# A change to a kernel

A Trainium2 kernel in Tile for eight cores. Each change is traced through the code before it is run; then its result is given, and at the end why.

## The inputs

From the reference program:

~~~python
kernel_name = 'mk_adj_resnorm_d2_adj_r2_be95af'
~~~

The reference program's inputs, by name, type and shape, before any split over the cores:

~~~text
x: bfloat16 [64, 128, 384]
adj: bfloat16 [64, 128, 128]
L0_gnn_W_left: bfloat16 [2, 384, 384]
L0_gnn_W_right: bfloat16 [2, 384, 384]
L0_gnn_W_lin: bfloat16 [2, 384, 384]
L0_gnn_b_lin: bfloat16 [2, 384]
L0_gnn_ln_a: bfloat16 [2, 384]
L0_gnn_ln_b: bfloat16 [2, 384]
L1_gnn_Wq: bfloat16 [384, 384]
L1_gnn_Wk: bfloat16 [384, 384]
L1_gnn_Wv: bfloat16 [384, 384]
L1_gnn_bv: bfloat16 [384]
L1_gnn_Wo: bfloat16 [384, 384]
L1_gnn_bo: bfloat16 [384]
~~~

## The kernel

This version passes the check below.

~~~python
import math
from contextlib import ExitStack
from concourse import mybir
import concourse.tile as tile
from concourse.libnrt import PhysicalAddress, get_dma_mask_from_physical, logical_to_physical_core_id
BF = mybir.dt.bfloat16
F32 = mybir.dt.float32
AF = mybir.ActivationFunctionType
OP = mybir.AluOpType
CORES = ("core_a", "core_b", "hbm")
H = 384
NB = 8
SIZES = (1, 1, 1, 1, 1, 1, 1, 1)
NS = len(SIZES)
FIRST = [sum(SIZES[:s]) for s in range(NS)]
TEMPER_INV = float(1.0 / (384.0 ** 0.5))
SCALE = float(384.0 ** -0.5)
BESSEL = float((384.0 / 383.0) ** 0.5)
LOGK = -22.0
KS = float(math.exp(LOGK))
LAT = {"PE": 197.0, "ACT": 155.0, "DVE": 135.0, "POOL": 85.0, "SP": 0.0}
STAGGER = 4000.000000
BANKS = {"b": 8}
BIAS = {"DVE": 200.000000, "POOL": 300.000000}
def input_shard_spec():
    return {"x": (CORES, None, None), "adj": (CORES, None, None)}
class Task:
    __slots__ = ("eng", "fn", "deps", "acq", "rel", "s", "succ", "cp", "ndep", "ready", "idx")
    def __init__(self, eng, fn, deps, acq, rel, s, ready, idx):
        self.eng, self.fn, self.acq, self.rel, self.s, self.ready, self.idx = eng, fn, acq, rel, s, ready, idx
        self.deps = [d for d in deps if d is not None]
        self.succ, self.cp, self.ndep = [], 0.0, len(self.deps)
        for d in self.deps:
            d.succ.append(self)
class Plan:
    def __init__(self):
        self.tasks = []
    def add(self, eng, fn, deps=(), acq=None, rel=None, s=0, ready=0.0):
        t = Task(eng if isinstance(eng, dict) else dict([eng]), fn, deps, acq, rel, s, ready, len(self.tasks))
        self.tasks.append(t)
        return t
    def run(self):
        for t in reversed(self.tasks):
            t.cp = min(t.eng.values()) + max([d.cp for d in t.succ], default=0.0) + max(LAT[e] for e in t.eng)
        free = {}
        slots = {k: [0.0] * n for k, n in BANKS.items()}
        pending = [t for t in self.tasks if t.ndep == 0]
        left = len(self.tasks)
        while left:
            best = None
            for t in pending:
                ready = t.ready
                if t.acq:
                    have = sorted(slots[t.acq[0]])
                    if len(have) < t.acq[1]:
                        continue
                    ready = max(ready, have[t.acq[1] - 1])
                e, d = min(t.eng.items(), key=lambda q: max(ready, free.get(q[0], 0.0)) + q[1] + BIAS.get(q[0], 0.0))
                st = max([ready] + list(free.values())) if e == "ALL" else max(ready, free.get(e, 0.0))
                key = (st, -(t.cp - t.s), t.idx)
                if best is None or key < best[0]:
                    best = (key, t, e, st, d)
            assert best is not None, "the banks are all held"
            _, t, e, st, d = best
            pending.remove(t)
            left -= 1
            if t.acq:
                have = sorted(slots[t.acq[0]])
                slots[t.acq[0]] = have[t.acq[1]:]
            end = st + d
            if e == "ALL":
                for g in ("PE", "ACT", "DVE", "POOL"):
                    free[g] = end
            else:
                free[e] = end
            if t.rel:
                slots[t.rel[0]] += [end + LAT[e]] * t.rel[1]
            if t.fn is not None:
                t.fn(e)
            for c in t.succ:
                c.ndep -= 1
                c.ready = max(c.ready, end + (LAT[e] if e != "PE" or "PE" not in c.eng else 0.0))
                if c.ndep == 0:
                    pending.append(c)
        return max(free.values())
def mm(n, k=1):
    return k * (0.515 * n + 3.0)
def act(n, ptr=0, sb=False):
    return 0.833 * n + (92.0 if sb else 50.0) + 93.0 * ptr
def dve(n, x=1.0):
    return 1.04 * n / x + 65.0
def kernel(tc: tile.TileContext, ins: dict, outs: list) -> None:
    nc = tc.nc
    out = outs[0]
    V, S, G, PE = nc.vector, nc.scalar, nc.gpsimd, nc.tensor
    plan = Plan()
    add = plan.add
    with ExitStack() as es:
        cst = es.enter_context(tc.sbuf_pool(name="cst", bufs=1))
        big = es.enter_context(tc.sbuf_pool(name="big", bufs=1))
        wk = es.enter_context(tc.sbuf_pool(name="wk", bufs=4))
        sm = es.enter_context(tc.sbuf_pool(name="sm", bufs=8))
        ps = es.enter_context(tc.psum_pool(name="ps", bufs=8))
        def bank(shape, dt=F32):
            return ps.tile(shape, dt, name="bk", tag="b", bufs=8)
        x_sb = cst.tile([128, NB, H], BF, name="x_sb")
        adj_sb = cst.tile([128, NB, 128], BF, name="adj_sb")
        w = {}
        at = {}
        xin = ins["x"].rearrange("b p f -> p b f")
        ain = ins["adj"].rearrange("b p f -> p b f")
        clock = [1280.0]
        def arrive(key, busy):
            clock[0] += busy
            at[key] = clock[0] + 1000.0
        def span(s):
            return slice(FIRST[s], FIRST[s] + SIZES[s])
        def load_w(key, src, eng):
            w[key] = cst.tile([128, 3, H], BF, name="w_" + key)
            eng.dma_start(out=w[key][:], in_=src.rearrange("(c p) h -> p c h", p=128))
            arrive(key, 880)
        def load_bc(key, src, eng):
            w[key] = cst.tile([128, H], BF, name="w_" + key)
            eng.dma_start(out=w[key][:], in_=src.rearrange("(o f) -> o f", o=1).broadcast_to([128, H]))
            arrive(key, 380)
        def load_col(key, dst, src):
            nc.sync.dma_start(out=dst, in_=src.rearrange("(c p) -> p c", p=128), allow_slow_non_contiguous=True)
            arrive(key, 280)
        def load_x(s, eng):
            eng.dma_start(out=x_sb[:, span(s)], in_=xin[:, span(s)])
            arrive("x%d" % s, 295 * SIZES[s])
        def per_stream(name, shape):
            return [big.tile(shape(SIZES[s]), BF, name="%s%d" % (name, s)) for s in range(NS)]
        hl = per_stream("hl", lambda g: [128, g, H + 1])
        vv = per_stream("vv", lambda g: [128, g, 12, 33])
        hT = per_stream("hT", lambda g: [128, 3, g * 128])
        gT = per_stream("gT", lambda g: [128, 3, 2, g * 128])
        qk = per_stream("qk", lambda g: [128, 3, 2, g * 128])
        adjT = per_stream("adjT", lambda g: [128, g, 128])
        M2 = per_stream("M2", lambda g: [128, g, 2, 128])
        EA = per_stream("EA", lambda g: [128, g, 128])
        x1 = per_stream("x1", lambda g: [128, g, H])
        sends = per_stream("sd", lambda g: [128, g, H])
        wT = {}
        def load_wT(key, src):
            wT[key] = cst.tile([128, 3, H], BF, name="wT_" + key)
            nc.sync.dma_start_transpose(out=wT[key][:], in_=src[:, :])
            arrive("T" + key, 1250)
        def load_xT(s):
            nc.sync.dma_start_transpose(out=hT[s][:], in_=ins["x"][span(s)].rearrange("b p f -> (b p) f"))
            arrive("xT%d" % s, 400 * SIZES[s])
        def load_adjT(s):
            nc.sync.dma_start_transpose(out=adjT[s][:].rearrange("p b n -> p (b n)"), in_=ins["adj"][span(s)].rearrange("b p f -> (b p) f"))
            arrive("aT%d" % s, 150 + 125 * SIZES[s])
        abT = cst.tile([128, 2, 3], BF, name="abT")
        bvT = cst.tile([128, 3], BF, name="bvT")
        def load_adj(s):
            nc.sync.dma_start(out=adj_sb[:, span(s)], in_=ain[:, span(s)])
            arrive("adj%d" % s, 110 + 180 * SIZES[s])
            load_adjT(s)
        load_xT(0)
        load_w("L0", ins["L0_gnn_W_left"][0], nc.scalar)
        load_w("R0", ins["L0_gnn_W_right"][0], nc.scalar)
        load_adj(0)
        load_wT("N0", ins["L0_gnn_W_lin"][0])
        load_bc("bl0", ins["L0_gnn_b_lin"][0], nc.sync)
        load_xT(1)
        load_adj(1)
        load_col("aT", abT[:, 0], ins["L0_gnn_ln_a"][0])
        load_col("bT", abT[:, 1], ins["L0_gnn_ln_b"][0])
        load_w("L1", ins["L0_gnn_W_left"][1], nc.sync)
        load_xT(2)
        load_adj(2)
        load_w("R1", ins["L0_gnn_W_right"][1], nc.sync)
        load_wT("N1", ins["L0_gnn_W_lin"][1])
        for s in range(3, NS):
            load_xT(s)
            load_adj(s)
        load_bc("bl1", ins["L0_gnn_b_lin"][1], nc.sync)
        load_bc("a1", ins["L0_gnn_ln_a"][1], nc.sync)
        load_bc("b1", ins["L0_gnn_ln_b"][1], nc.sync)
        load_x(0, nc.sync)
        for k, n in (("q", "Wq"), ("k", "Wk"), ("v", "Wv"), ("o", "Wo")):
            load_wT(k, ins["L1_gnn_" + n])
        load_col("bv", bvT[:], ins["L1_gnn_bv"])
        load_bc("bo", ins["L1_gnn_bo"], nc.sync)
        for s in range(1, NS):
            load_x(s, nc.sync)
        ident = cst.tile([128, 128], BF, name="ident")
        G.memset(ident[:], 1.0)
        heat = bank([128, 128])
        for _ in range(30):
            PE.matmul(heat[:], lhsT=ident[:], rhs=ident[:], start=True, stop=True)
        G.affine_select(out=ident[:], in_=ident[:], compare_op=OP.is_equal, fill=0.0, base=0, pattern=[[-1, 128]], channel_multiplier=1)
        half = cst.tile([128, 2], F32, name="half")
        nhalf = cst.tile([128, 2], F32, name="nhalf")
        G.memset(half[:], 0.5)
        logk = cst.tile([128, 1], F32, name="logk")
        G.memset(logk[:], LOGK)
        G.memset(nhalf[:], -0.5)
        abF = cst.tile([128, 2, 3], F32, name="abF")
        for s in range(NS):
            G.memset(hl[s][:, :, H:H + 1], 1.0)
            G.memset(vv[s][:, :, :, 32:33], 1.0)
        def copy(e, o, i):
            if e == "ACT":
                S.copy(out=o, in_=i)
            elif e == "DVE":
                V.tensor_copy(out=o, in_=i)
            else:
                G.tensor_copy(out=o, in_=i)
        ab_t = add(("DVE", 70), lambda e: V.tensor_copy(out=abF[:], in_=abT[:]), ready=at["bT"])
        nb1 = cst.tile([128, H], BF, name="nb1")
        nb1_t = add(("DVE", 170), lambda e: V.tensor_scalar(out=nb1[:], in0=w["b1"][:], scalar1=-1.0, scalar2=None, op0=OP.mult), ready=at["b1"])
        bob = {}
        def bo_pe(e):
            rep = wk.tile([128, 3, 128], BF, name="rep", bufs=1)
            V.tensor_copy(out=rep[:], in_=bvT[:].rearrange("p (c o) -> p c o", o=1).broadcast_to([128, 3, 128]))
            bob["p"] = p = bank([128, H])
            for c in range(3):
                PE.matmul(p[:], lhsT=rep[:, c, :], rhs=wT["o"][:, c, :], start=(c == 0), stop=(c == 2))
        bo_p = add(("PE", mm(H, 3)), bo_pe, acq=("b", 1), ready=max(at["bo"], at["To"]))
        bo_t = add(("DVE", dve(H)), lambda e: V.tensor_tensor(out=w["bo"][:], in0=bob["p"][:], in1=w["bo"][:], op=OP.add), [bo_p], rel=("b", 1))
        def tok_transpose(s, src_fn, deps, evac, ready=0.0):
            box = {}
            def pe(e):
                box["t"] = t = bank([128, 3, SIZES[s] * 128], BF)
                for c in range(3):
                    for b in range(SIZES[s]):
                        PE.transpose(t[:, c, b * 128:(b + 1) * 128], src_fn(b, c), ident[:])
            p = add(("PE", mm(128, 3 * SIZES[s])), pe, deps, acq=("b", 1), s=FIRST[s] * STAGGER, ready=ready)
            return evac(box, p)
        def stream(s):
            GB = SIZES[s]
            TOK = GB * 128
            bs = range(GB)
            T = lambda eng, fn, deps=(), **k: add(eng, fn, deps, s=FIRST[s] * STAGGER, **k)
            ht = []
            htr = at["xT%d" % s]
            m0 = T(("POOL", 90 + 130 * GB), lambda e: G.affine_select(out=M2[s][:, :, 0, :], in_=adjT[s][:], compare_op=OP.is_ge, fill=0.0, base=0, pattern=[[0, GB], [-1, 128]], channel_multiplier=1), ready=at["aT%d" % s])
            m1 = T(("POOL", 90 + 130 * GB), lambda e: G.affine_select(out=M2[s][:, :, 1, :], in_=adj_sb[:, span(s), :], compare_op=OP.is_gt, fill=0.0, base=0, pattern=[[0, GB], [1, 128]], channel_multiplier=-1), ready=at["adj%d" % s])
            xb_t = [T(("POOL", 866), lambda e, b=b: G.tensor_tensor(out=x_sb[:, FIRST[s] + b, :], in0=x_sb[:, FIRST[s] + b, :], in1=w["b1"][:], op=OP.add), ready=max(at["b1"], at["x%d" % s])) for b in bs]
            for l in range(2):
                gt = []
                for hc in range(3):
                    box = {}
                    def g_pe(e, hc=hc, box=box, l=l):
                        box["p"] = p = bank([128, 2, TOK])
                        for side, key in enumerate(("L%d" % l, "R%d" % l)):
                            for oc in range(3):
                                PE.matmul(p[:, side], lhsT=w[key][:, oc, hc * 128:(hc + 1) * 128], rhs=hT[s][:, oc, :], start=(oc == 0), stop=(oc == 2))
                    p = T(("PE", mm(TOK, 6)), g_pe, ht, acq=("b", 1), ready=max(at["R%d" % l], htr))
                    gt.append(T({"ACT": act(2 * TOK), "DVE": dve(2 * TOK)}, lambda e, hc=hc, box=box: copy(e, gT[s][:, hc], box["p"][:]), [p], rel=("b", 1)))
                hlt = []
                for b in bs:
                    box = {}
                    def h_pe(e, b=b, box=box, l=l):
                        box["p"] = p = bank([128, H])
                        for hc in range(3):
                            PE.matmul(p[:], lhsT=hT[s][:, hc, b * 128:(b + 1) * 128], rhs=wT["N%d" % l][:, hc, :], start=(hc == 0), stop=(hc == 2))
                    p = T(("PE", mm(H, 3)), h_pe, ht, acq=("b", 1), ready=max(at["TN%d" % l], htr))
                    hlt.append(T(("DVE", dve(H)), lambda e, b=b, box=box, l=l: V.tensor_tensor(out=hl[s][:, b, 0:H], in0=box["p"][:], in1=w["bl%d" % l][:], op=OP.add), [p], rel=("b", 1), ready=at["bl%d" % l]))
                st = {}
                def u_pe(e, st=st):
                    st["u"] = up = bank([128, GB, 2, 128])
                    for b in bs:
                        for hc in range(3):
                            PE.matmul(up[:, b], lhsT=hT[s][:, hc, b * 128:(b + 1) * 128], rhs=gT[s][:, hc, :, b * 128:(b + 1) * 128], start=(hc == 0), stop=(hc == 2))
                def prod(e, st=st):
                    st["prod"] = t = wk.tile([128, GB, 2, 128], BF, name="prod")
                    V.tensor_tensor(out=t[:], in0=st["u"][:], in1=M2[s][:], op=OP.mult)
                def usum(e, st=st):
                    st["us"] = t = wk.tile([128, GB, 128], BF, name="us")
                    eng = V if e == "DVE" else G
                    eng.tensor_tensor(out=t[:], in0=st["prod"][:, :, 0, :], in1=st["prod"][:, :, 1, :], op=OP.add)
                def uexp(e, st=st):
                    st["ex"] = t = wk.tile([128, GB, 128], BF, name="ex")
                    S.activation(out=t[:], in_=st["us"][:], func=AF.Exp, scale=TEMPER_INV, bias=logk[:])
                def emul(e, st=st):
                    st["eT"] = t = wk.tile([128, GB, 128], BF, name="eT")
                    eng = V if e == "DVE" else G
                    eng.tensor_tensor(out=t[:], in0=st["ex"][:], in1=adjT[s][:], op=OP.mult)
                p = T(("PE", mm(256, 3 * GB)), u_pe, gt + ht, acq=("b", 1))
                p = T(("DVE", dve(2 * TOK)), prod, [p, m0, m1], rel=("b", 1))
                p = T({"DVE": dve(TOK, 2), "POOL": 90 + 2.08 * TOK}, usum, [p])
                p = T(("ACT", act(TOK, 1, True)), uexp, [p])
                et = T({"DVE": dve(TOK, 2), "POOL": 90 + 2.08 * TOK}, emul, [p])
                st["mv"], st["den"], st["c"], st["z"] = [None], [None], [None] * GB, [None] * GB
                ln = []
                for b in bs:
                    def c_pe(e, b=b, st=st):
                        st["c"][b] = c = bank([128, H + 1])
                        PE.matmul(c[:], lhsT=st["eT"][:, b, :], rhs=hl[s][:, b, :], start=True, stop=True)
                    def c_st(e, b=b, st=st):
                        if st["mv"][0] is None:
                            st["mv"][0] = sm.tile([128, GB, 2], F32, name="mv")
                            st["den"][0] = sm.tile([128, GB], F32, name="den")
                        c = st["c"][b]
                        q = sm.tile([128, 6], F32, name="st")
                        V.bn_stats(out=q[:], in_=c[:, 0:H])
                        V.bn_aggr(out=st["mv"][0][:, b, :], in_=q[:])
                        V.tensor_scalar(out=st["den"][0][:, b:b + 1], in0=c[:, H:H + 1], scalar1=1e-10 * KS, scalar2=1e-3, op0=OP.add, op1=OP.mult)
                    p = T(("PE", mm(H)), c_pe, [et, hlt[b]], acq=("b", 1))
                    ln.append(T(("DVE", 732), c_st, [p]))
                def powr(e, st=st):
                    st["sd"] = t = sm.tile([128, GB], F32, name="sdv")
                    G.tensor_tensor(out=t[:], in0=st["mv"][0][:, :, 1], in1=half[:, 0:GB], op=OP.pow)
                def small(e, st=st):
                    rr = sm.tile([128, GB], F32, name="rr")
                    V.scalar_tensor_tensor(out=rr[:], in0=st["sd"][:], scalar=BESSEL, in1=st["den"][0][:], op0=OP.mult, op1=OP.add)
                    st["r"] = r = sm.tile([128, GB], F32, name="r")
                    V.reciprocal(out=r[:], in_=rr[:])
                    st["nb"] = nb = sm.tile([128, GB], F32, name="nb")
                    V.scalar_tensor_tensor(out=nb[:], in0=st["mv"][0][:, :, 0], scalar=-1.0, in1=r[:], op0=OP.mult, op1=OP.mult)
                p = T(("POOL", 345 + 160 * GB), powr, ln)
                p = T(("DVE", 477), small, [p])
                zt = []
                for b in bs:
                    def zf(e, b=b, st=st):
                        st["z"][b] = z = wk.tile([128, H], BF, name="z", bufs=10)
                        if e == "ACT":
                            S.activation(out=z[:], in_=st["c"][b][:, 0:H], func=AF.Identity, scale=st["r"][:, b:b + 1], bias=st["nb"][:, b:b + 1])
                        else:
                            V.tensor_scalar(out=z[:], in0=st["c"][b][:, 0:H], scalar1=st["r"][:, b:b + 1], scalar2=st["nb"][:, b:b + 1], op0=OP.mult, op1=OP.add)
                    zt.append(T({"ACT": act(H, 2), "DVE": 585}, zf, [p], rel=("b", 1)))
                if l == 0:
                    def relu(box, p):
                        r = []
                        for c in range(3):
                            r.append(T(("ACT", act(TOK, 2)), lambda e, c=c: S.activation(out=hT[s][:, c, :], in_=box["t"][:, c, :], func=AF.Relu, scale=abF[:, 0, c:c + 1], bias=abF[:, 1, c:c + 1]), [p, ab_t], rel=("b", 1) if c == 2 else None))
                        return r
                    ht = tok_transpose(s, lambda b, c, st=st: st["z"][b][:, c * 128:(c + 1) * 128], zt, relu)
            xs = [x_sb[:, FIRST[s] + b, :] for b in bs]
            ea = T(("ACT", act(TOK, 0, True)), lambda e: S.activation(out=EA[s][:], in_=adjT[s][:], func=AF.Exp), ready=at["aT%d" % s])
            f = {"mv": [None]}
            ln = []
            for b in bs:
                z = lambda b=b, st=st: st["z"][b]
                def m1f(e, z=z):
                    (V if e == "DVE" else G).tensor_tensor(out=z()[:], in0=z()[:], in1=w["a1"][:], op=OP.mult)
                def a1f(e, z=z):
                    V.tensor_tensor(out=z()[:], in0=z()[:], in1=nb1[:], op=OP.max)
                def resid(e, z=z, b=b):
                    (V if e == "DVE" else G).tensor_tensor(out=xs[b], in0=z()[:], in1=xs[b], op=OP.add)
                def stats(e, b=b):
                    if f["mv"][0] is None:
                        f["mv"][0] = sm.tile([128, GB, 2], F32, name="mvx")
                    q = sm.tile([128, 6], F32, name="st")
                    V.bn_stats(out=q[:], in_=xs[b])
                    V.bn_aggr(out=f["mv"][0][:, b, :], in_=q[:])
                p = T({"DVE": dve(H, 2), "POOL": 866}, m1f, [zt[b]], ready=at["b1"])
                p = T(("DVE", dve(H, 2)), a1f, [p, nb1_t])
                p = T({"DVE": dve(H, 2), "POOL": 866}, resid, [p, xb_t[b]])
                ln.append(T(("DVE", 671), stats, [p]))
            def pw(e):
                f["r"] = r = sm.tile([128, GB], F32, name="rx")
                G.tensor_scalar(out=r[:], in0=f["mv"][0][:, :, 1], scalar1=1e-5, scalar2=None, op0=OP.add)
                G.tensor_tensor(out=r[:], in0=r[:], in1=nhalf[:, 0:GB], op=OP.pow)
            p = T(("POOL", 740 + 160 * GB), pw, ln)
            x1t = []
            for b in bs:
                x1t.append(T({"DVE": 290}, lambda e, b=b: (V if e == "DVE" else G).tensor_scalar(out=x1[s][:, b, :], in0=xs[b], scalar1=f["mv"][0][:, b, 0:1], scalar2=f["r"][:, b:b + 1], op0=OP.subtract, op1=OP.mult), [p]))
            trp = []
            def ev(box, p):
                trp.append(p)
                return [T({"DVE": dve(3 * TOK, 2), "ACT": act(3 * TOK)}, lambda e: copy(e, hT[s][:], box["t"][:]), [p], rel=("b", 1))]
            ht = tok_transpose(s, lambda b, c: x1[s][:, b, c * 128:(c + 1) * 128], x1t, ev)
            x1b = [T({"POOL": 866, "DVE": dve(H, 2)}, lambda e, b=b: (V if e == "DVE" else G).tensor_tensor(out=x1[s][:, b, :], in0=x1[s][:, b, :], in1=w["bo"][:], op=OP.add), [trp[0], bo_t]) for b in bs]
            qkt = []
            for c in range(3):
                box = {}
                def qk_pe(e, c=c, box=box):
                    box["p"] = p = bank([128, 2, TOK])
                    for i, key in enumerate("qk"):
                        for hc in range(3):
                            PE.matmul(p[:, i], lhsT=wT[key][:, hc, c * 128:(c + 1) * 128], rhs=hT[s][:, hc, :], start=(hc == 0), stop=(hc == 2))
                p = T(("PE", mm(TOK, 6)), qk_pe, ht, acq=("b", 1), ready=at["Tk"])
                qkt.append(T({"ACT": act(2 * TOK), "DVE": dve(2 * TOK)}, lambda e, c=c, box=box: copy(e, qk[s][:, c], box["p"][:]), [p], rel=("b", 1)))
            vt = []
            for b in bs:
                box = {}
                def v_pe(e, b=b, box=box):
                    box["p"] = p = bank([128, 12, 32])
                    for hc in range(3):
                        PE.matmul(p[:], lhsT=hT[s][:, hc, b * 128:(b + 1) * 128], rhs=wT["v"][:, hc, :], start=(hc == 0), stop=(hc == 2))
                p = T(("PE", mm(H, 3)), v_pe, ht, acq=("b", 1), ready=at["Tv"])
                vt.append(T({"ACT": act(H), "DVE": dve(H)}, lambda e, b=b, box=box: copy(e, vv[s][:, b, :, 0:32], box["p"][:]), [p], rel=("b", 1)))
            fin = [attn(s, b, qkt, vt[b], ea, x1b[b]) for b in bs]
            if s == 0:
                fin.append(T(("POOL", 100), lambda e: meet(), qkt))
            T(("SP", 100), lambda e: send(s), fin)
        def attn(s, b, qkt, vt, ea, x1b):
            T = lambda eng, fn, deps=(), **k: add(eng, fn, deps, s=(FIRST[s] + b) * STAGGER, **k)
            tk = slice(b * 128, (b + 1) * 128)
            d = {}
            def s_pe(e):
                d["banks"] = banks = [bank([128, 3, 128]) for _ in range(4)]
                for c in range(3):
                    for j in range(4):
                        pr = slice(32 * j, 32 * j + 32)
                        PE.matmul(banks[j][:, c, :], lhsT=qk[s][pr, c, 1, tk], rhs=qk[s][pr, c, 0, tk], start=True, stop=True)
            sp = T(("PE", 420), s_pe, qkt, acq=("b", 4))
            pt = []
            for j in range(4):
                def ex(e, j=j):
                    if "P" not in d:
                        d["P"] = wk.tile([128, 4, 3, 128], BF, name="P")
                    S.activation(out=d["P"][:, j], in_=d["banks"][j][:], func=AF.Exp, scale=SCALE)
                pt.append(T(("ACT", act(H)), ex, [sp], rel=("b", 1)))
            pmt = []
            for j in (0, 2):
                def pm(e, j=j):
                    Pf = d["P"][:, j:j + 2].rearrange("p j c n -> p (j c) n")
                    V.tensor_tensor(out=Pf, in0=Pf, in1=EA[s][:, b, :].rearrange("p (o n) -> p o n", o=1).broadcast_to([128, 6, 128]), op=OP.mult)
                pmt.append(T(("DVE", 467), pm, pt[j:j + 2] + [ea]))
            def pv(e):
                d["o"] = o = bank([128, 12, 33])
                for c in range(3):
                    for j in range(4):
                        h = c * 4 + j
                        PE.matmul(o[:, h, :], lhsT=d["P"][:, j, c, :], rhs=vv[s][:, b, h, :], start=True, stop=True)
            p = T(("PE", 310), pv, pmt + [vt], acq=("b", 1))
            def nrm(e):
                rs = sm.tile([128, 12, 1], F32, name="rs")
                V.reciprocal(out=rs[:], in_=d["o"][:, :, 32:33])
                d["on"] = o = wk.tile([128, 12, 32], BF, name="o")
                V.tensor_tensor(out=o[:], in0=d["o"][:, :, 0:32], in1=rs[:].broadcast_to([128, 12, 32]), op=OP.mult)
            p = T(("DVE", 736), nrm, [p], rel=("b", 1))
            def tr(e):
                d["t"] = t = bank([128, 3, 128], BF)
                of = d["on"][:].rearrange("p h d -> p (h d)")
                for c in range(3):
                    PE.transpose(t[:, c, :], of[:, c * 128:(c + 1) * 128], ident[:])
            p = T(("PE", mm(128, 3)), tr, [p], acq=("b", 1))
            def oc(e):
                d["oT"] = o = wk.tile([128, 3, 128], BF, name="oT")
                copy(e, o[:], d["t"][:])
            p = T({"DVE": dve(H, 2), "ACT": act(H)}, oc, [p], rel=("b", 1))
            def wo(e):
                d["y"] = y = bank([128, H])
                PE.matmul(y[:], lhsT=ident[:], rhs=x1[s][:, b, :], start=True, stop=False)
                for c in range(3):
                    PE.matmul(y[:], lhsT=d["oT"][:, c, :], rhs=wT["o"][:, c, :], start=False, stop=(c == 2))
            p = T(("PE", mm(H, 4)), wo, [p, x1b], acq=("b", 1))
            def st(e):
                d["mv"] = mv = sm.tile([128, 2], F32, name="mvy")
                q = sm.tile([128, 6], F32, name="st")
                V.bn_stats(out=q[:], in_=d["y"][:])
                V.bn_aggr(out=mv[:], in_=q[:])
            p = T(("DVE", 667), st, [p])
            def pw(e):
                d["r"] = r = sm.tile([128, 1], F32, name="ry")
                G.tensor_scalar(out=r[:], in0=d["mv"][:, 1:2], scalar1=1e-5, scalar2=None, op0=OP.add)
                G.tensor_tensor(out=r[:], in0=r[:], in1=nhalf[:, 0:1], op=OP.pow)
                d["nb"] = nb = sm.tile([128, 1], F32, name="nby")
                G.tensor_scalar(out=nb[:], in0=d["mv"][:, 0:1], scalar1=r[:], scalar2=-1.0, op0=OP.mult, op1=OP.mult)
            p = T(("POOL", 950), pw, [p])
            def yf(e):
                if e == "ACT":
                    S.activation(out=sends[s][:, b, :], in_=d["y"][:], func=AF.Identity, scale=d["r"][:], bias=d["nb"][:])
                else:
                    V.tensor_scalar(out=sends[s][:, b, :], in0=d["y"][:], scalar1=d["mv"][:, 0:1], scalar2=d["r"][:], op0=OP.subtract, op1=OP.mult)
            return T({"DVE": 585, "ACT": act(H, 2)}, yf, [p], rel=("b", 1))
        groups = [list(range(8))]
        o4 = out.rearrange("(r b) p f -> p r b f", r=8)
        rvs = [big.tile([128, 8, g * H], BF, name="rv%d" % s) for s, g in enumerate(SIZES)]
        chan = {}
        def meet():
            chan["cc"] = chan["late"].enter_context(tc.collective(replica_groups=groups, shared_outs=[t[:] for t in rvs], sems=len(rvs)))
        def send(s):
            rv, mine = rvs[s], sends[s]
            cc, sem = chan["cc"], chan["cc"].sems[s]
            for arm in tc.SwitchCoreId([mybir.EngineType.Pool, mybir.EngineType.SP], n=128):
                rank = arm.logical % 8
                phys = lambda r: logical_to_physical_core_id(arm.logical - rank + r, arm.node_id_4, trn_type="TRN2")
                if rank:
                    pa = PhysicalAddress.from_phys(phys(0), node_id=arm.node_id_4)
                    cc.remote_dma(rv[:, rank], mine[:].rearrange("p b f -> p (b f)"), remote_sem=sem, pid=pa.pnc, routing_id=pa.rid, dma_engine_mask=get_dma_mask_from_physical(arm.pa.phys, phys(0)))
                else:
                    cc.wait_entry_barrier(synchronizes=[rv[:]])
                    cc.wait_inc(sem, sum(bin(get_dma_mask_from_physical(phys(r), arm.pa.phys)).count("1") for r in range(1, 8)), acquire=[rv[:]])
                    nc.sync.dma_start(out=o4[:, 0, span(s), :], in_=mine[:])
                    for r in (1, 4):
                        q = 3 if r == 1 else 4
                        if SIZES[s] == 1:
                            nc.sync.dma_start(out=o4[:, r:r + q, FIRST[s], :], in_=rv[:, r:r + q])
                        else:
                            for k in range(r, r + q):
                                nc.sync.dma_start(out=o4[:, k, span(s), :], in_=rv[:, k].rearrange("p (b f) -> p b f", f=H))
        for s in range(NS):
            stream(s)
        ET = mybir.EngineType
        with tc.manual_schedule(engines={ET.PE, ET.Activation, ET.DVE, ET.Pool}):
            with ExitStack() as late:
                chan["late"] = late
                plan.run()
~~~

## The check

Each version is built for the chip and then run in the instruction-level simulator with its race detector on. The run must end, and the outputs must be finite and agree with the reference within bounds. A version can fail by a data race, a semaphore race, a deadlock, NaN or inf, wrong values, a read of memory that it has not written, or a refusal by the build. The simulator fills memory that was never written with NaN and refuses most reads of bytes that still belong to an earlier tile. Tile gives a tile its slot at its first write; tiles of one tag take their slots in the order in which the code first writes them, while other ready work may be reordered; a deadlock over slots is found when the kernel is built.

## Change 1, to the kernel above

~~~diff
--- before.py
+++ after.py
@@ -10,18 +10,21 @@
 CORES = ("core_a", "core_b", "hbm")
 H = 384
 NB = 8
-SIZES = (1, 1, 1, 1, 1, 1, 1, 1)
+SIZES = (1,) * 8
 NS = len(SIZES)
+CHECKS = ((0, 1, 2), (3, 4, 5), (6,), (7,))
+SAFE = (1e30, 1e24)
+SAFE_ADJ = 20.0
 FIRST = [sum(SIZES[:s]) for s in range(NS)]
 TEMPER_INV = float(1.0 / (384.0 ** 0.5))
 SCALE = float(384.0 ** -0.5)
 BESSEL = float((384.0 / 383.0) ** 0.5)
 LOGK = -22.0
 KS = float(math.exp(LOGK))
-LAT = {"PE": 197.0, "ACT": 155.0, "DVE": 135.0, "POOL": 85.0, "SP": 0.0}
-STAGGER = 4000.000000
+LAT = {"ALL": 0.0, "PE": 197.0, "ACT": 155.0, "DVE": 135.0, "POOL": 85.0, "SP": 0.0}
+STAGGER = 2000.0
 BANKS = {"b": 8}
-BIAS = {"DVE": 200.000000, "POOL": 300.000000}
+BIAS = {"DVE": 400.0, "POOL": 0.0}
 def input_shard_spec():
     return {"x": (CORES, None, None), "adj": (CORES, None, None)}
 class Task:
@@ -70,7 +73,7 @@
             end = st + d
             if e == "ALL":
                 for g in ("PE", "ACT", "DVE", "POOL"):
-                    free[g] = end
+                    free[g] = max(t.ready, free.get(g, 0.0)) + d
             else:
                 free[e] = end
             if t.rel:
@@ -115,6 +118,9 @@
             at[key] = clock[0] + 1000.0
         def span(s):
             return slice(FIRST[s], FIRST[s] + SIZES[s])
+        def after(key, b0, b1):
+            for b in range(b0, b1):
+                at["%s%d" % (key, b)] = clock[0] + 1000.0
         def load_w(key, src, eng):
             w[key] = cst.tile([128, 3, H], BF, name="w_" + key)
             eng.dma_start(out=w[key][:], in_=src.rearrange("(c p) h -> p c h", p=128))
@@ -126,9 +132,11 @@
         def load_col(key, dst, src):
             nc.sync.dma_start(out=dst, in_=src.rearrange("(c p) -> p c", p=128), allow_slow_non_contiguous=True)
             arrive(key, 280)
-        def load_x(s, eng):
-            eng.dma_start(out=x_sb[:, span(s)], in_=xin[:, span(s)])
-            arrive("x%d" % s, 295 * SIZES[s])
+        def load_x(b0, b1):
+            nc.sync.dma_start(out=x_sb[:, b0:b1], in_=xin[:, b0:b1])
+            for b in range(b0, b1):
+                arrive("x%d" % b, 300)
+            after("x", b0, b1)
         def per_stream(name, shape):
             return [big.tile(shape(SIZES[s]), BF, name="%s%d" % (name, s)) for s in range(NS)]
         hl = per_stream("hl", lambda g: [128, g, H + 1])
@@ -136,9 +144,10 @@
         hT = per_stream("hT", lambda g: [128, 3, g * 128])
         gT = per_stream("gT", lambda g: [128, 3, 2, g * 128])
         qk = per_stream("qk", lambda g: [128, 3, 2, g * 128])
-        adjT = per_stream("adjT", lambda g: [128, g, 128])
-        M2 = per_stream("M2", lambda g: [128, g, 2, 128])
-        EA = per_stream("EA", lambda g: [128, g, 128])
+        xT = cst.tile([128, 3, NB * 128], BF, name="xT")
+        adjT = cst.tile([128, NB, 128], BF, name="adjT")
+        M2 = cst.tile([128, NB, 2, 128], BF, name="M2")
+        EA = cst.tile([128, NB, 128], BF, name="EA")
         x1 = per_stream("x1", lambda g: [128, g, H])
         sends = per_stream("sd", lambda g: [128, g, H])
         wT = {}
@@ -146,46 +155,46 @@
             wT[key] = cst.tile([128, 3, H], BF, name="wT_" + key)
             nc.sync.dma_start_transpose(out=wT[key][:], in_=src[:, :])
             arrive("T" + key, 1250)
-        def load_xT(s):
-            nc.sync.dma_start_transpose(out=hT[s][:], in_=ins["x"][span(s)].rearrange("b p f -> (b p) f"))
-            arrive("xT%d" % s, 400 * SIZES[s])
-        def load_adjT(s):
-            nc.sync.dma_start_transpose(out=adjT[s][:].rearrange("p b n -> p (b n)"), in_=ins["adj"][span(s)].rearrange("b p f -> (b p) f"))
-            arrive("aT%d" % s, 150 + 125 * SIZES[s])
+        def load_xT(b0, b1):
+            nc.sync.dma_start_transpose(out=xT[:, :, b0 * 128:b1 * 128], in_=ins["x"][b0:b1].rearrange("b p f -> (b p) f"))
+            arrive("xT", 110 + 336 * (b1 - b0))
+            after("xT", b0, b1)
+        groups_a = ((0, 2), (2, 4), (4, 8))
+        def load_adj(g):
+            b0, b1 = groups_a[g]
+            nc.sync.dma_start_transpose(out=adjT[:, b0:b1].rearrange("p b n -> p (b n)"), in_=ins["adj"][b0:b1].rearrange("b p f -> (b p) f"))
+            arrive("aT%d" % g, 110 + 112 * (b1 - b0))
+            nc.sync.dma_start(out=adj_sb[:, b0:b1], in_=ain[:, b0:b1])
+            arrive("adj%d" % g, 182 * (b1 - b0))
         abT = cst.tile([128, 2, 3], BF, name="abT")
         bvT = cst.tile([128, 3], BF, name="bvT")
-        def load_adj(s):
-            nc.sync.dma_start(out=adj_sb[:, span(s)], in_=ain[:, span(s)])
-            arrive("adj%d" % s, 110 + 180 * SIZES[s])
-            load_adjT(s)
-        load_xT(0)
+        load_xT(0, 1)
         load_w("L0", ins["L0_gnn_W_left"][0], nc.scalar)
         load_w("R0", ins["L0_gnn_W_right"][0], nc.scalar)
         load_adj(0)
+        load_xT(1, 3)
         load_wT("N0", ins["L0_gnn_W_lin"][0])
         load_bc("bl0", ins["L0_gnn_b_lin"][0], nc.sync)
-        load_xT(1)
         load_adj(1)
+        load_xT(3, 8)
+        load_adj(2)
         load_col("aT", abT[:, 0], ins["L0_gnn_ln_a"][0])
         load_col("bT", abT[:, 1], ins["L0_gnn_ln_b"][0])
         load_w("L1", ins["L0_gnn_W_left"][1], nc.sync)
-        load_xT(2)
-        load_adj(2)
         load_w("R1", ins["L0_gnn_W_right"][1], nc.sync)
         load_wT("N1", ins["L0_gnn_W_lin"][1])
-        for s in range(3, NS):
-            load_xT(s)
-            load_adj(s)
         load_bc("bl1", ins["L0_gnn_b_lin"][1], nc.sync)
         load_bc("a1", ins["L0_gnn_ln_a"][1], nc.sync)
         load_bc("b1", ins["L0_gnn_ln_b"][1], nc.sync)
-        load_x(0, nc.sync)
-        for k, n in (("q", "Wq"), ("k", "Wk"), ("v", "Wv"), ("o", "Wo")):
-            load_wT(k, ins["L1_gnn_" + n])
+        load_x(0, 2)
+        load_wT("q", ins["L1_gnn_Wq"])
+        load_wT("k", ins["L1_gnn_Wk"])
+        load_x(2, 8)
+        load_wT("v", ins["L1_gnn_Wv"])
+        load_wT("o", ins["L1_gnn_Wo"])
         load_col("bv", bvT[:], ins["L1_gnn_bv"])
         load_bc("bo", ins["L1_gnn_bo"], nc.sync)
-        for s in range(1, NS):
-            load_x(s, nc.sync)
+        load_bc("bvr", ins["L1_gnn_bv"], nc.sync)
         ident = cst.tile([128, 128], BF, name="ident")
         G.memset(ident[:], 1.0)
         heat = bank([128, 128])
@@ -230,16 +239,25 @@
                         PE.transpose(t[:, c, b * 128:(b + 1) * 128], src_fn(b, c), ident[:])
             p = add(("PE", mm(128, 3 * SIZES[s])), pe, deps, acq=("b", 1), s=FIRST[s] * STAGGER, ready=ready)
             return evac(box, p)
+        masks = []
+        for g, (b0, b1) in enumerate(groups_a):
+            n = (b1 - b0) * 128
+            bb = slice(b0, b1)
+            m0 = add(("POOL", 110 + 0.95 * n), lambda e, bb=bb, b0=b0, b1=b1: G.affine_select(out=M2[:, bb, 0, :], in_=adjT[:, bb], compare_op=OP.is_ge, fill=0.0, base=0, pattern=[[0, b1 - b0], [-1, 128]], channel_multiplier=1), ready=at["aT%d" % g])
+            m1 = add(("POOL", 110 + 0.95 * n), lambda e, bb=bb, b0=b0, b1=b1: G.affine_select(out=M2[:, bb, 1, :], in_=adj_sb[:, bb], compare_op=OP.is_gt, fill=0.0, base=0, pattern=[[0, b1 - b0], [1, 128]], channel_multiplier=-1), ready=at["adj%d" % g])
+            ea = add(("ACT", act(n, 0, True)), lambda e, bb=bb: S.activation(out=EA[:, bb], in_=adjT[:, bb], func=AF.Exp), s=12000.0, ready=at["aT%d" % g])
+            masks.append((m0, m1, ea))
         def stream(s):
             GB = SIZES[s]
             TOK = GB * 128
             bs = range(GB)
             T = lambda eng, fn, deps=(), **k: add(eng, fn, deps, s=FIRST[s] * STAGGER, **k)
             ht = []
-            htr = at["xT%d" % s]
-            m0 = T(("POOL", 90 + 130 * GB), lambda e: G.affine_select(out=M2[s][:, :, 0, :], in_=adjT[s][:], compare_op=OP.is_ge, fill=0.0, base=0, pattern=[[0, GB], [-1, 128]], channel_multiplier=1), ready=at["aT%d" % s])
-            m1 = T(("POOL", 90 + 130 * GB), lambda e: G.affine_select(out=M2[s][:, :, 1, :], in_=adj_sb[:, span(s), :], compare_op=OP.is_gt, fill=0.0, base=0, pattern=[[0, GB], [1, 128]], channel_multiplier=-1), ready=at["adj%d" % s])
-            xb_t = [T(("POOL", 866), lambda e, b=b: G.tensor_tensor(out=x_sb[:, FIRST[s] + b, :], in0=x_sb[:, FIRST[s] + b, :], in1=w["b1"][:], op=OP.add), ready=max(at["b1"], at["x%d" % s])) for b in bs]
+            htr = max(at["xT%d" % b] for b in range(FIRST[s], FIRST[s] + SIZES[s]))
+            m0, m1, ea = masks[[g for g, (b0, b1) in enumerate(groups_a) if b0 <= FIRST[s] < b1][0]]
+            xb_t = [T(("POOL", 866), lambda e, b=b: G.tensor_tensor(out=x_sb[:, FIRST[s] + b, :], in0=x_sb[:, FIRST[s] + b, :], in1=w["b1"][:], op=OP.add), ready=max(at["b1"], at["x%d" % (FIRST[s] + b)])) for b in bs]
+            tok0 = slice(FIRST[s] * 128, (FIRST[s] + GB) * 128)
+            hsrc = lambda l: xT[:, :, tok0] if l == 0 else hT[s][:]
             for l in range(2):
                 gt = []
                 for hc in range(3):
@@ -248,7 +266,7 @@
                         box["p"] = p = bank([128, 2, TOK])
                         for side, key in enumerate(("L%d" % l, "R%d" % l)):
                             for oc in range(3):
-                                PE.matmul(p[:, side], lhsT=w[key][:, oc, hc * 128:(hc + 1) * 128], rhs=hT[s][:, oc, :], start=(oc == 0), stop=(oc == 2))
+                                PE.matmul(p[:, side], lhsT=w[key][:, oc, hc * 128:(hc + 1) * 128], rhs=hsrc(l)[:, oc, :], start=(oc == 0), stop=(oc == 2))
                     p = T(("PE", mm(TOK, 6)), g_pe, ht, acq=("b", 1), ready=max(at["R%d" % l], htr))
                     gt.append(T({"ACT": act(2 * TOK), "DVE": dve(2 * TOK)}, lambda e, hc=hc, box=box: copy(e, gT[s][:, hc], box["p"][:]), [p], rel=("b", 1)))
                 hlt = []
@@ -257,18 +275,18 @@
                     def h_pe(e, b=b, box=box, l=l):
                         box["p"] = p = bank([128, H])
                         for hc in range(3):
-                            PE.matmul(p[:], lhsT=hT[s][:, hc, b * 128:(b + 1) * 128], rhs=wT["N%d" % l][:, hc, :], start=(hc == 0), stop=(hc == 2))
+                            PE.matmul(p[:], lhsT=hsrc(l)[:, hc, b * 128:(b + 1) * 128], rhs=wT["N%d" % l][:, hc, :], start=(hc == 0), stop=(hc == 2))
                     p = T(("PE", mm(H, 3)), h_pe, ht, acq=("b", 1), ready=max(at["TN%d" % l], htr))
                     hlt.append(T(("DVE", dve(H)), lambda e, b=b, box=box, l=l: V.tensor_tensor(out=hl[s][:, b, 0:H], in0=box["p"][:], in1=w["bl%d" % l][:], op=OP.add), [p], rel=("b", 1), ready=at["bl%d" % l]))
                 st = {}
-                def u_pe(e, st=st):
+                def u_pe(e, st=st, l=l):
                     st["u"] = up = bank([128, GB, 2, 128])
                     for b in bs:
                         for hc in range(3):
-                            PE.matmul(up[:, b], lhsT=hT[s][:, hc, b * 128:(b + 1) * 128], rhs=gT[s][:, hc, :, b * 128:(b + 1) * 128], start=(hc == 0), stop=(hc == 2))
+                            PE.matmul(up[:, b], lhsT=hsrc(l)[:, hc, b * 128:(b + 1) * 128], rhs=gT[s][:, hc, :, b * 128:(b + 1) * 128], start=(hc == 0), stop=(hc == 2))
                 def prod(e, st=st):
                     st["prod"] = t = wk.tile([128, GB, 2, 128], BF, name="prod")
-                    V.tensor_tensor(out=t[:], in0=st["u"][:], in1=M2[s][:], op=OP.mult)
+                    V.tensor_tensor(out=t[:], in0=st["u"][:], in1=M2[:, span(s)], op=OP.mult)
                 def usum(e, st=st):
                     st["us"] = t = wk.tile([128, GB, 128], BF, name="us")
                     eng = V if e == "DVE" else G
@@ -279,7 +297,7 @@
                 def emul(e, st=st):
                     st["eT"] = t = wk.tile([128, GB, 128], BF, name="eT")
                     eng = V if e == "DVE" else G
-                    eng.tensor_tensor(out=t[:], in0=st["ex"][:], in1=adjT[s][:], op=OP.mult)
+                    eng.tensor_tensor(out=t[:], in0=st["ex"][:], in1=adjT[:, span(s)], op=OP.mult)
                 p = T(("PE", mm(256, 3 * GB)), u_pe, gt + ht, acq=("b", 1))
                 p = T(("DVE", dve(2 * TOK)), prod, [p, m0, m1], rel=("b", 1))
                 p = T({"DVE": dve(TOK, 2), "POOL": 90 + 2.08 * TOK}, usum, [p])
@@ -331,7 +349,6 @@
                         return r
                     ht = tok_transpose(s, lambda b, c, st=st: st["z"][b][:, c * 128:(c + 1) * 128], zt, relu)
             xs = [x_sb[:, FIRST[s] + b, :] for b in bs]
-            ea = T(("ACT", act(TOK, 0, True)), lambda e: S.activation(out=EA[s][:], in_=adjT[s][:], func=AF.Exp), ready=at["aT%d" % s])
             f = {"mv": [None]}
             ln = []
             for b in bs:
@@ -385,10 +402,12 @@
                         PE.matmul(p[:], lhsT=hT[s][:, hc, b * 128:(b + 1) * 128], rhs=wT["v"][:, hc, :], start=(hc == 0), stop=(hc == 2))
                 p = T(("PE", mm(H, 3)), v_pe, ht, acq=("b", 1), ready=at["Tv"])
                 vt.append(T({"ACT": act(H), "DVE": dve(H)}, lambda e, b=b, box=box: copy(e, vv[s][:, b, :, 0:32], box["p"][:]), [p], rel=("b", 1)))
-            fin = [attn(s, b, qkt, vt[b], ea, x1b[b]) for b in bs]
+            held.append(attn(s, 0, qkt, vt[0], ea, x1b[0]))
             if s == 0:
-                fin.append(T(("POOL", 100), lambda e: meet(), qkt))
-            T(("SP", 100), lambda e: send(s), fin)
+                T(("POOL", 100), lambda e: meet(), qkt)
+            for group in CHECKS:
+                if group[-1] == s:
+                    check(group)
         def attn(s, b, qkt, vt, ea, x1b):
             T = lambda eng, fn, deps=(), **k: add(eng, fn, deps, s=(FIRST[s] + b) * STAGGER, **k)
             tk = slice(b * 128, (b + 1) * 128)
@@ -411,7 +430,7 @@
             for j in (0, 2):
                 def pm(e, j=j):
                     Pf = d["P"][:, j:j + 2].rearrange("p j c n -> p (j c) n")
-                    V.tensor_tensor(out=Pf, in0=Pf, in1=EA[s][:, b, :].rearrange("p (o n) -> p o n", o=1).broadcast_to([128, 6, 128]), op=OP.mult)
+                    V.tensor_tensor(out=Pf, in0=Pf, in1=EA[:, FIRST[s] + b, :].rearrange("p (o n) -> p o n", o=1).broadcast_to([128, 6, 128]), op=OP.mult)
                 pmt.append(T(("DVE", 467), pm, pt[j:j + 2] + [ea]))
             def pv(e):
                 d["o"] = o = bank([128, 12, 33])
@@ -421,11 +440,11 @@
                         PE.matmul(o[:, h, :], lhsT=d["P"][:, j, c, :], rhs=vv[s][:, b, h, :], start=True, stop=True)
             p = T(("PE", 310), pv, pmt + [vt], acq=("b", 1))
             def nrm(e):
-                rs = sm.tile([128, 12, 1], F32, name="rs")
-                V.reciprocal(out=rs[:], in_=d["o"][:, :, 32:33])
+                rs = RS[:, s].rearrange("p (h o) -> p h o", o=1)
+                V.reciprocal(out=rs, in_=d["o"][:, :, 32:33])
                 d["on"] = o = wk.tile([128, 12, 32], BF, name="o")
-                V.tensor_tensor(out=o[:], in0=d["o"][:, :, 0:32], in1=rs[:].broadcast_to([128, 12, 32]), op=OP.mult)
-            p = T(("DVE", 736), nrm, [p], rel=("b", 1))
+                V.tensor_tensor(out=o[:], in0=d["o"][:, :, 0:32], in1=rs.broadcast_to([128, 12, 32]), op=OP.mult)
+            p = nt = T(("DVE", 736), nrm, [p], rel=("b", 1))
             def tr(e):
                 d["t"] = t = bank([128, 3, 128], BF)
                 of = d["on"][:].rearrange("p h d -> p (h d)")
@@ -460,7 +479,101 @@
                     S.activation(out=sends[s][:, b, :], in_=d["y"][:], func=AF.Identity, scale=d["r"][:], bias=d["nb"][:])
                 else:
                     V.tensor_scalar(out=sends[s][:, b, :], in0=d["y"][:], scalar1=d["mv"][:, 0:1], scalar2=d["r"][:], op0=OP.subtract, op1=OP.mult)
-            return T({"DVE": 585, "ACT": act(H, 2)}, yf, [p], rel=("b", 1))
+            return nt, T({"DVE": 585, "ACT": act(H, 2)}, yf, [p], rel=("b", 1))
+        held = []
+        RS = cst.tile([128, NB, 12], F32, name="RS")
+        ones = cst.tile([128, 1], BF, name="ones")
+        G.memset(ones[:], 1.0)
+        amax = cst.tile([128, 1], F32, name="amax")
+        def adj_range(e):
+            V.tensor_reduce(out=amax[:], in_=adj_sb[:].rearrange("p b n -> p (b n)"), axis=mybir.AxisListType.X, op=OP.max, apply_absolute_value=True)
+            V.tensor_scalar(out=amax[:], in0=amax[:], scalar1=SAFE_ADJ, scalar2=None, op0=OP.is_le)
+        adj_ok = add(("DVE", 1300), adj_range, s=20000.0, ready=at["adj%d" % (len(groups_a) - 1)])
+        def check(group):
+            T = lambda eng, fn, deps=(), **k: add(eng, fn, deps, s=FIRST[group[-1]] * STAGGER - 3000.0, **k)
+            d = {}
+            def test(e):
+                r = RS[:, group[0]:group[-1] + 1].rearrange("p b h -> p (b h)")
+                t = sm.tile([128, 12 * len(group)], F32, name="ok")
+                V.tensor_scalar(out=t[:], in0=r, scalar1=SAFE[0], scalar2=amax[:], op0=OP.is_ge, op1=OP.mult)
+                V.scalar_tensor_tensor(out=t[:], in0=r, scalar=SAFE[1], in1=t[:], op0=OP.is_le, op1=OP.mult)
+                V.scalar_tensor_tensor(out=t[:], in0=r, scalar=1.0 / 128.0, in1=t[:], op0=OP.not_equal, op1=OP.mult)
+                d["g"] = g = sm.tile([128, 1], BF, name="okmin")
+                V.tensor_reduce(out=g[:], in_=t[:], axis=mybir.AxisListType.X, op=OP.min)
+            def total(e):
+                d["p"] = p = bank([1, 1])
+                PE.matmul(p[:], lhsT=d["g"][:], rhs=ones[:], start=True, stop=True)
+            def flag(e):
+                d["f"] = f = sm.tile([1, 1], mybir.dt.int32, name="flag")
+                V.tensor_scalar(out=f[:], in0=d["p"][:], scalar1=127.5, scalar2=None, op0=OP.is_lt)
+            def guard(e):
+                v = nc.values_load(d["f"][0:1, 0:1], min_val=0, max_val=1)
+                with tc.If(v == 1):
+                    for s in group:
+                        exact(s)
+                for s in group:
+                    send(s)
+            p = T(("DVE", 500), test, [held[s][0] for s in group] + [adj_ok])
+            p = T(("PE", 30), total, [p], acq=("b", 1))
+            p = T(("DVE", 80), flag, [p], rel=("b", 1))
+            T(("ALL", 700), guard, [p] + [held[s][1] for s in group])
+        def exact(s):
+            X = mybir.AxisListType.X
+            o = wk.tile([128, 12, 32], BF, name="o")
+            ov = o[:].rearrange("p (c j) d -> p c j d", j=4)
+            bvv = w["bvr"][:].rearrange("p (c j d) -> p c j d", j=4, d=32)
+            wide = lambda t, n: t[:].rearrange("p (c o) -> p c o", o=1).broadcast_to([128, 3, n])
+            for j in range(4):
+                pr = slice(32 * j, 32 * j + 32)
+                p = bank([128, 3, 128])
+                for c in range(3):
+                    PE.matmul(p[:, c, :], lhsT=qk[s][pr, c, 0, :], rhs=qk[s][pr, c, 1, :], start=True, stop=True)
+                a = wk.tile([128, 3, 128], F32, name="xa", bufs=2)
+                V.scalar_tensor_tensor(out=a[:], in0=p[:], scalar=SCALE, in1=adj_sb[:, s:s + 1, :].broadcast_to([128, 3, 128]), op0=OP.mult, op1=OP.add)
+                mx, mn, pad, sm_, r = [sm.tile([128, 3], F32, name=n) for n in ("xmx", "xmn", "xpad", "xsum", "xr")]
+                V.tensor_reduce(out=mx[:], in_=a[:], axis=X, op=OP.max)
+                V.tensor_reduce(out=mn[:], in_=a[:], axis=X, op=OP.min)
+                V.tensor_scalar(out=pad[:], in0=mx[:], scalar1=0.0, scalar2=None, op0=OP.is_equal)
+                V.scalar_tensor_tensor(out=pad[:], in0=mn[:], scalar=0.0, in1=pad[:], op0=OP.is_equal, op1=OP.mult)
+                V.tensor_tensor(out=a[:], in0=a[:], in1=wide(mx, 128), op=OP.subtract)
+                pe = wk.tile([128, 3, 128], BF, name="xe", bufs=2)
+                S.activation(out=pe[:], in_=a[:], func=AF.Exp)
+                V.tensor_reduce(out=sm_[:], in_=pe[:], axis=X, op=OP.add)
+                V.reciprocal(out=r[:], in_=sm_[:])
+                V.scalar_tensor_tensor(out=mn[:], in0=pad[:], scalar=-1.0, in1=r[:], op0=OP.mult, op1=OP.mult)
+                V.tensor_tensor(out=r[:], in0=r[:], in1=mn[:], op=OP.add)
+                V.tensor_tensor(out=pe[:], in0=pe[:], in1=wide(r, 128), op=OP.mult)
+                t = bank([128, 3, 128], BF)
+                for c in range(3):
+                    PE.transpose(t[:, c, :], pe[:, c, :], ident[:])
+                et = wk.tile([128, 3, 128], BF, name="xt", bufs=2)
+                S.copy(out=et[:], in_=t[:])
+                q = bank([128, 3, 32])
+                for c in range(3):
+                    PE.matmul(q[:, c, :], lhsT=et[:, c, :], rhs=vv[s][:, 0, c * 4 + j, 0:32], start=True, stop=True)
+                pb = wk.tile([128, 3, 32], BF, name="xb", bufs=2)
+                V.tensor_tensor(out=pb[:], in0=bvv[:, :, j, :], in1=wide(pad, 32), op=OP.mult)
+                V.tensor_tensor(out=ov[:, :, j, :], in0=q[:], in1=pb[:], op=OP.subtract)
+            project(s, o)
+        def project(s, o):
+            t = bank([128, 3, 128], BF)
+            of = o[:].rearrange("p h d -> p (h d)")
+            for c in range(3):
+                PE.transpose(t[:, c, :], of[:, c * 128:(c + 1) * 128], ident[:])
+            oT = wk.tile([128, 3, 128], BF, name="oT")
+            S.copy(out=oT[:], in_=t[:])
+            y = bank([128, H])
+            PE.matmul(y[:], lhsT=ident[:], rhs=x1[s][:, 0, :], start=True, stop=False)
+            for c in range(3):
+                PE.matmul(y[:], lhsT=oT[:, c, :], rhs=wT["o"][:, c, :], start=False, stop=(c == 2))
+            mv = sm.tile([128, 2], F32, name="mvy")
+            q = sm.tile([128, 6], F32, name="st")
+            V.bn_stats(out=q[:], in_=y[:])
+            V.bn_aggr(out=mv[:], in_=q[:])
+            r = sm.tile([128, 1], F32, name="ry")
+            G.tensor_scalar(out=r[:], in0=mv[:, 1:2], scalar1=1e-5, scalar2=None, op0=OP.add)
+            G.tensor_tensor(out=r[:], in0=r[:], in1=nhalf[:, 0:1], op=OP.pow)
+            V.tensor_scalar(out=sends[s][:, 0, :], in0=y[:], scalar1=mv[:, 0:1], scalar2=r[:], op0=OP.subtract, op1=OP.mult)
         groups = [list(range(8))]
         o4 = out.rearrange("(r b) p f -> p r b f", r=8)
         rvs = [big.tile([128, 8, g * H], BF, name="rv%d" % s) for s, g in enumerate(SIZES)]
~~~

### Trace

**Step 1. Inventory, in diff order.**
- Constants: `SIZES` is the same tuple. `CHECKS`, `SAFE` and `SAFE_ADJ` are new. `LAT` gains "ALL", and `STAGGER` and `BIAS` change.
- `Plan.run`: the "ALL" branch sets `free[g]` per engine.
- Loads: `xT`, `adjT`, `M2` and `EA` become whole `cst` tiles. x, x transposed and adj arrive in ranges, and `bvr` is new.
- `masks`: three groups of affine_select and Exp. `stream` reads `hsrc(l)`.
- `attn`: `RS` replaces the `rs` tiles, and `nt` is returned with the final task.
- `check`: tags `ok`, `okmin`, `flag`, one bank, and a guard holding `tc.If` and the sends.
- `exact` and `project`: new tags `xa`, `xe`, `xt`, `xb`, `xmx`, `xmn`, `xpad`, `xsum`, `xr`; existing tags `o`, `oT`, `mvy`, `st`, `ry`; banks of tag `b`.

**Step 2. Are all slices of the merged tiles written?** `load_xT` runs over (0,1), (1,3), (3,8), which is columns 0–127, 128–383 and 384–1023. Groups (0,2), (2,4), (4,8) cover `adjT`, `adj_sb`, both halves of `M2`, and `EA`. `load_x` covers (0,2), (2,8). Stream 0 reads columns 0–127 and mask group 0; stream 3 reads 384–511 and group 1; stream 7 reads 896–1023 and group 2. Layer 1 reads `hT[s]`, first written by `relu`, which precedes it through `ht`. The transposes all stay on `nc.sync`, so there is one transposing stream.

**Step 3. Does every key and closure resolve?** `after` sets `xT0`..`xT7` and `x0`..`x7`; `aT0`..`aT2` and `adj0`..`adj2` exist. `u_pe` now binds `l=l`. `held`, `check` and `exact` are defined before the final loop calls `stream(s)`. `held[s]` has been appended when `check(group)` runs with `group[-1] == s`.

**Step 4. Space.** Constants with x, adj, weights and broadcasts come to 35,840 bytes; seven per-stream tiles take 6,938 × 8 = 55,504; the merged tiles 14,336; `rvs` 49,152; `wk` old tags 32,000; new `wk` tags 3,072 + 1,536 + 1,536 + 384 = 6,528. That is 193,360, plus roughly 8 KiB of small tiles. The Trainium skill's SBUF page gives about 208 KiB usable, so more than 5 KiB remains.

**Step 5. Which branch is taken?** `test` computes `r >= 1e30`, then multiplies by `r <= 1e24`. No value satisfies both, so `t` is 0 everywhere, `g` is 0 and the total is 0. `is_lt 127.5` gives 1, and `v == 1` holds on every core. `exact` therefore runs for all eight streams, and its arithmetic decides the output.

**Step 6. Is `exact` the same function as `attn`?** `lhsT=qk[..., 0, :]`, `rhs=qk[..., 1, :]` gives [query, key]; `attn` formed [key, query] with `EA` from `adjT`. Adding `adj_sb[:, s:s+1, :]` in [query, key] form matches. Heads are `c * 4 + j` in both. After the maximum is subtracted, every sum is at least 1, so the reciprocal is finite. After the transpose, `et` holds keys on partitions, so its product with `vv[s]` gives [query, 32].
For a row of zero scores `pad` is 1, `r - r` is 0 and `o` is `-bv`. That cancels the bv·Wo folded into `w["bo"]`, which `x1b` has put in `x1`. For another row `pad` is 0, giving P·v. The values agree.

**Step 7. Operands.** Each DVE instruction in `exact` has at most one PSUM input: `p` with `adj_sb`, then `q` with `pb`. GpSimd touches only `mv`, `r` and `nhalf`, all in SBUF. `S.copy` reads PSUM. Scores are three 128-column fp32 blocks, 1,536 bytes, in one bank. Each matmul has `start=True` on its own columns and no group is left open, so the cleared bits lose nothing. `g` is a bf16 minimum of 0/1 values; the sum feeding `reciprocal` lands in fp32.

**Step 8. Could different row tiles collide in a bank?** The PSUM page reports that TensorE writes from different row tiles into one bank can collide. Each `j` has its own `p`, and a slot passes on only after `V.scalar_tensor_tensor` has read it. The transpose writes another tile. Closed by `p = bank([128, 3, 128])` inside the `j` loop.

**Step 9. Can `meet` come after a send?** The dependency from `fin` is gone. `meet` depends on stream 0's `qkt` alone, with `s=0` and cp 185. The first guard has `s=1000` and cp about 700. The guard's start is the maximum over the engines' `free`, never below POOL's, and on a tie `meet` ranks better (−185 against 300). It is emitted first.

**Step 10. Rewrites of `sends[s]`.** `yf` writes it, `project` rewrites it in the If, and `send` reads it after the If. The guard depends on `held[s][1]`, so `yf` is earlier in the code, and Tile tracks the tile's accesses. Each `send` keeps `sems[s]`, so the counts per semaphore do not change.

**Step 11. Do the banks inside the If deadlock?** The guard has no `acq`, yet `exact` takes banks. They are used in sequence and each has its readers inside the block, so one free slot suffices. The danger is eight outer banks whose readers are emitted after the guard.
The guard's key is `max` over all engines' `free`, so work able to start earlier goes first. On a tie its cp − s is −300 for the first group, and unfinished streams with long cp usually outrank it. It is thus chosen in a lull, when ready readers have been emitted. Still, `c` is held over `powr` and `y` over `pw`, so the printed lines do not prove that a slot is free. The same question for `o`, four slots, is milder, since `tr` soon follows `nrm`. The full planned order cannot be formed by hand.

**Step 12. Weighing.** No certain fault appeared. The riskiest new access is `exact`'s first bank write inside the always-taken If; what favours it is `st = max([ready] + list(free.values()))`, which delays the guard past ready readers, though it is not a guarantee. A slot deadlock found by the build is the leading alternative, with wrong values well behind. The forecast is a pass.

Verdict before the run: it passes the check (chance of passing: 66 in 100).

### Result

The version deadlocked.

~~~text
concourse.bass_interp.DeadlockException: Deadlock detected!
Tile bk_2169 (needed by I-2167, BassTileConditionalBlock from kernel.py::511) is waiting for a slot of tag 'b' of pool 'ps' (bufs=8); only 1 of that tag's slots is held (by bk_2148), but this control-flow block can't start until as many are free as its body uses.
If the tiles on a line above must be live at the same time, raise bufs= for their tag or give some of them another tag.
Core 0, ins I-2660, BassTileSwitchBlock from kernel.py::586 deadlocked waiting for instruction I-2331, InstTensorScalarPtr from kernel.py::576 to complete in instruction I-2660
Core 0, ins I-2660, BassTileSwitchBlock from kernel.py::586 deadlocked waiting for instruction I-2167, BassTileConditionalBlock from kernel.py::511 to start in instruction I-2660
Core 0, ins I-2853, BassTileSwitchBlock from kernel.py::586 deadlocked waiting for instruction I-2495, InstTensorScalarPtr from kernel.py::576 to complete in instruction I-2853
Core 0, ins I-2853, BassTileSwitchBlock from kernel.py::586 deadlocked waiting for instruction I-2810, InstRemoteDMAHostgenTriggerAnt from kernel.py::591 to start in instruction I-2853
Core 0, ins I-2853, BassTileSwitchBlock from kernel.py::586 deadlocked waiting for instruction I-2722, InstRemoteDMAHostgenTriggerAnt from kernel.py::591 to start in instruction I-2853
Core 0, ins I-2853, BassTileSwitchBlock from kernel.py::586 deadlocked waiting for instruction I-2848, InstRemoteWaitInc from kernel.py::594 to start in instruction I-2853
~~~

## Trying a fix

Step 11 of the trace raised this danger but settled on one free slot being enough. The message says that the `tc.If` block (I-2167, needing bk_2169) waits although only bk_2148 holds a slot of tag 'b': the block starts only when as many slots are free as its body uses. `exact` and `project` write 3 × 4 + 2 = 14 tiles of that tag per stream, so the block wants all 8. The guard has no `acq`; a bank written before it and read after it, likely bk_2148, therefore blocks it forever, and the `send` switches behind it. A repair must give the body slots that no outer tile holds. Asking the planner for 8 free banks would leave the same slip in tags `o` and `oT`, so separate tags are the surer place.

~~~diff
--- before.py
+++ after.py
@@ -24,5 +24,5 @@
 LAT = {"ALL": 0.0, "PE": 197.0, "ACT": 155.0, "DVE": 135.0, "POOL": 85.0, "SP": 0.0}
 STAGGER = 2000.0
-BANKS = {"b": 8}
+BANKS = {"b": 7}
 BIAS = {"DVE": 400.0, "POOL": 0.0}
 def input_shard_spec():
@@ -106,5 +106,7 @@
         ps = es.enter_context(tc.psum_pool(name="ps", bufs=8))
         def bank(shape, dt=F32):
-            return ps.tile(shape, dt, name="bk", tag="b", bufs=8)
+            return ps.tile(shape, dt, name="bk", tag="b", bufs=7)
+        def xbank(shape, dt=F32):
+            return ps.tile(shape, dt, name="xk", tag="xk", bufs=1)
         x_sb = cst.tile([128, NB, H], BF, name="x_sb")
         adj_sb = cst.tile([128, NB, 128], BF, name="adj_sb")
@@ -519,6 +521,7 @@
             T(("ALL", 700), guard, [p] + [held[s][1] for s in group])
         def exact(s):
+            bank = xbank
             X = mybir.AxisListType.X
-            o = wk.tile([128, 12, 32], BF, name="o")
+            o = wk.tile([128, 12, 32], BF, name="xo", bufs=2)
             ov = o[:].rearrange("p (c j) d -> p c j d", j=4)
             bvv = w["bvr"][:].rearrange("p (c j d) -> p c j d", j=4, d=32)
@@ -557,9 +560,10 @@
             project(s, o)
         def project(s, o):
+            bank = xbank
             t = bank([128, 3, 128], BF)
             of = o[:].rearrange("p h d -> p (h d)")
             for c in range(3):
                 PE.transpose(t[:, c, :], of[:, c * 128:(c + 1) * 128], ident[:])
-            oT = wk.tile([128, 3, 128], BF, name="oT")
+            oT = wk.tile([128, 3, 128], BF, name="xoT", bufs=2)
             S.copy(out=oT[:], in_=t[:])
             y = bank([128, H])
@@ -567,9 +571,9 @@
             for c in range(3):
                 PE.matmul(y[:], lhsT=oT[:, c, :], rhs=wT["o"][:, c, :], start=False, stop=(c == 2))
-            mv = sm.tile([128, 2], F32, name="mvy")
-            q = sm.tile([128, 6], F32, name="st")
+            mv = sm.tile([128, 2], F32, name="xmv")
+            q = sm.tile([128, 6], F32, name="xst")
             V.bn_stats(out=q[:], in_=y[:])
             V.bn_aggr(out=mv[:], in_=q[:])
-            r = sm.tile([128, 1], F32, name="ry")
+            r = sm.tile([128, 1], F32, name="xry")
             G.tensor_scalar(out=r[:], in0=mv[:, 1:2], scalar1=1e-5, scalar2=None, op0=OP.add)
             G.tensor_tensor(out=r[:], in0=r[:], in1=nhalf[:, 0:1], op=OP.pow)
~~~

Every tile written inside the block now has a tag used only there, so no outer tile can hold its slots. Seven banks plus one stay within eight. In the body each bank is read before the next is written, so one suffices. Outside, `s_pe` needs 4 of 7, and no releasing task acquires a bank. The new tags add 3,072 bytes in `wk` and under 1 KiB in `sm`. Wrong values in `exact`, or a race hidden so far, remain the main risk. Chance of passing: 77 in 100.

The patched version passed the check.

The run confirms that the block can start once its banks have their own tag; the patched version was not run on a chip. It cures the fault. Outside work gives up one of eight banks, and one slot serialises the body's banks. The separate `wk` and `sm` tags were not tested alone. "Every tile written inside the block now has a tag used only there" is false of `sends[s]`, which `yf` also writes. `SAFE = (1e30, 1e24)` still admits no value, so the fallback always runs.

## Why change 1 failed

The rule is in the message: a control-flow block is one unit, and its slots must be free before it starts. Seven free slots of tag `b` were not enough here. Before the change no task held a runtime `If` with pool tiles in it: each planned bank was reserved through `acq`, and its last reader was emitted before the plan gave the slot on. `guard` asked for nothing, so the plan could emit it while a bank was live, and `manual_schedule` keeps that order.

Building stopped while instructions were being ordered, so there was no program and nothing reached a chip.

The trace in hindsight. Step 11 went wrong: "They are used in sequence and each has its readers inside the block, so one free slot suffices." For the tiles first written inside it, the block must find free, before it starts, as many slots of a tag as its body uses, and sequential reuse inside the body does not lower that number. It cannot need more than the tag has: in the patched version the private tag has one slot, no outer tile holds it, and it serves every bank of the body in turn.

The step had the right place. It noted that `guard` has no `acq` and that `c` and `y` are held over later tasks, but asked only whether one slot was free. It also put the danger at "eight outer banks", where one held bank was enough. The printed code gave the count it skipped: 14 `bank` calls per stream against `BANKS = {"b": 8}`, with no reservation in `T(("ALL", 700), guard, ...)`. The preference for ready readers that step 12 relies on is a start-time heuristic and empties no bank.

The milder worry there about tag `o` was not reported by any run; the patched version removes it with `xo`. The always-taken branch in step 5 recounts correctly, and `SAFE` is not altered by the patch.

To carry over. When pool tiles are first written inside a runtime `If`, count the slots the whole body asks for in each tag, up to the number the tag has, and check that as many are free when the block starts. Sequential reuse inside the body does not reduce that to one in a tag shared with outside work; a tag used only in the body keeps its slots free of outer tiles.
